# A change to a kernel

A Trainium2 kernel in raw Bass for eight cores. Each change is traced through the code before it is run; then its result is given, and at the end why.

## The inputs

From the reference program:

~~~python
kernel_name = 'mk_seq_postln_d1_jaxref_r4_e8eba2'
~~~

The reference program's inputs, by name, type and shape, before any split over the cores:

~~~text
L0_attn_x: float32 [1, 4096, 512]
L0_attn_Wq: float32 [512, 512]
L0_attn_Wk: float32 [512, 512]
L0_attn_Wv: float32 [512, 512]
L0_attn_Wg: float32 [512, 512]
L0_attn_Wp: float32 [512, 512]
L0_ffn_W_up: float32 [2048, 512]
L0_ffn_W_gate: float32 [2048, 512]
L0_ffn_W_down: float32 [512, 2048]
~~~

## The kernel

This version passes the check below. Parts that the changes do not touch are left out, as marked.

~~~python
from contextlib import ExitStack
import numpy as np
import concourse.bass as bass
import concourse.mybir as mybir
from concourse.alu_op_type import AluOpType as ALU
ACT = mybir.ActivationFunctionType
AX = mybir.AxisListType
F32 = mybir.dt.float32
F32R = mybir.dt.float32r
F16 = mybir.dt.float16
F8 = mybir.dt.float8e4
P = 128
CORES = 8
TOKENS, D, E = 4096, 512, 2048
KT = D // P
ET = E // P
OWN = TOKENS // CORES
TT = OWN // P
PREFIX = (TOKENS - OWN) // P
BLOCK_OF_CORE = (7, 5, 2, 0, 6, 4, 3, 1)
FIRST = 4
PAIRS = (PREFIX - FIRST) // 2
HALF = D // 2
X_SLOTS = 2
KV_SLOTS = 4
T_SLOTS = 4
PIECE = 1024
MATS = 3
PER_MAT = D * E // (P * PIECE)
PIECES = MATS * PER_MAT
# ... lines 31 to 37 stand in the diff
LAST_PARTS = [slice(0, D - P), slice(D - P, D)]
ROW_SCALE = 64.0
H_SCALE = 8.0
RMS_EPS = float(np.finfo(np.float32).eps)
LN_EPS = 1e-5
NORM_FLOOR = 1e-30
QUANT_EPS = 1e-8
V_, K_ = range(2)
UP, GATE = range(2)
PARTS = ((0, 0), (0, 1), (1, 0))
EARLY = [("fv", t) for t in range(FIRST)] + [("fk", t) for t in range(FIRST)]
PLAIN = [(kind, c) for c in range(FIRST, FIRST + 2) for kind in ("pk", "pv")]
OWNED = [(kind, m) for kind in ("k", "v", "q", "g", "s") for m in range(4)]
FULL = EARLY + PLAIN + OWNED
# ... lines 52 to 59 left out
ORDER_FULL = {use: n + 1 for n, use in enumerate(FULL)}
# ... lines 61 to 67 left out
PRODUCTS = ("P1", "P2", "P6", "P7", "P5", "P3", "P4")
A11, A12, A22, S1, S2, S3, S4 = range(7)
T1, T2, T3, T4 = range(4)
# ... lines 71 to 102 left out
def coded(t):
    return CODE_ORDER.index(t) + 1
# ... lines 105 to 116 left out
def build(nc, x_first, x_rows, x_pairs, x_own_t, x_own_rows, w_vk, w_late, w_ffn, out):
    ctx = ExitStack()
    def sem(name):
        return ctx.enter_context(nc.semaphore(name))
    def sb(name, shape, dt, where=ctx):
        return where.enter_context(nc.sbuf_tensor(name, shape, dt))
    def overlay(*lives):
        made = []
        for n, life in enumerate(lives):
            stack = ctx if n == len(lives) - 1 else ExitStack()
            made.append([sb(*buffer, stack) for buffer in life])
            if stack is not ctx:
                stack.close()
        return made
    causal = sb("causal", [P, P], F32)
    ident = sb("ident", [P, P], F32)
    ones = sb("ones", [P, P], F32)
    warm = sb("warm", [P, 1], F32)
    minus_half = sb("minus_half", [P, FIRST], F32)
    minus_one = sb("minus_one", [P, 2], F32)
    norm = sb("norm", [P, PREFIX], F32R)
    rest = sb("rest", [P, PREFIX], F32)
    ident_r = sb("ident_r", [P, P], F32R)
    ssq = sb("ssq", [P, PREFIX], F32)
    rms = sb("rms", [P, PREFIX], F32)
    ssq_own = sb("ssq_own", [P, TT], F32)
    rms_own = sb("rms_own", [P, TT], F32)
    asum = sb("asum", [P, PIECES], F32)
    msum = sb("msum", [P, MATS], F32)
    msum_all = sb("msum_all", [P, MATS], F32)
    scale = sb("scale", [P, MATS], F32)
    thr = sb("thr", [P, MATS], F32)
    nthr = sb("nthr", [P, MATS], F32)
    ffn_scale = sb("ffn_scale", [P, 6], F32)
    stats = sb("stats", [P, TT, 6], F32)
    ln = sb("ln", [P, TT, 2], F32)
    rstd = sb("rstd", [P, TT], F32)
    shift = sb("shift", [P, TT], F32)
    stats2 = sb("stats2", [P, TT + 1, 6], F32)
    ln2 = sb("ln2", [P, TT, 2], F32)
    rstd2 = sb("rstd2", [P, TT], F32)
    (raw_vk, raw_first), (_, stage_e), (codes,) = overlay(
# ... lines 159 to 167 stand in the diff
        [("w_q", [P, 2, KT, D], F32R), ("w_g", [P, 2, KT, D], F32R)],
        [("kv", [P, 2, KT, D], F32R)],
        [("hT", [P, 2, ET, OWN], F16)])
    (rows,), (late,) = overlay(
        [("rows", [P, X_SLOTS, 2, D], F32)],
        [("late", [P, LATE_SLOTS, 2, D], F32)])
# ... lines 174 to 186 stand in the diff
        [("x_odd", [P, 2, 7, HALF], F32R), ("stage_s", [P, PIECE], F32)],
        [("gate_place", [P, KT, OWN], F32), ("stage_c", [P, 2, PIECE], F32)],
        [("gateT", [P, KT, OWN], F32), ("sT", [P, 2, (4 + 3 + 2 + 1) * P], F32R)])
    (u32, y32, yT, silu_u, h32), (kT, v_own), (kv_parts,) = overlay(
        [("u32", [P, TT, D], F32), ("y32", [P, TT, D], F32), ("yT", [P, 2, KT, OWN], F16), ("silu_u", [P, 2, OWN], F32),
# ... lines 192 to 198 stand in the diff
    below = sb("below", [P, PIECE], F16)
# ... lines 200 to 205 stand in the diff
        return x_odd if q % 2 else x_even
    def combined_raw(q):
        return odd_raw if q % 2 else even_raw
    def slot_of_piece(s):
        if s < RESIDENT:
            return stage_r[:, s, :]
        if s < STREAM:
            return stage_e[:, (s - RESIDENT + 2) % SPARE, :]
        if s == STREAM:
            return stage_s[:]
        return stage_d[:] if s == STREAM + 3 else stage_c[:, s - STREAM - 1, :]
    def bank(use):
        kind, n = use
        if kind == "fk":
            return state[n]
        if kind == "fv":
            return work[n]
        if use in PLAIN:
            return work[PLAIN.index(use)]
        return work[(ORDER_OWN[use] + 3) % 4]
    bank_x, bank_z = work[0], work[2]
    def bank_y(q):
        return work[1] if q % 2 else work[3]
    def norm_bank(q):
        return bank_y(q)
    def slot32(use):
        return t32[:, (ORDER_SPLIT[use] - 1) % T_SLOTS, :]
    def columns(use):
        return OWN - P * use[1] if use[0] == "s" else D
    def parts_of(use, part):
# ... lines 236 to 242 left out
        if kind == "s":
            return score_parts(n, part)
        return kv_parts[:, n % KV_SLOTS, kind in ("fv", "pv"), part, :]
    def score_parts(j, part):
        first = sum(OWN - P * i for i in range(j))
        return sT[:, part, first:first + OWN - P * j]
    warm_ready, ones_ready, consts_ready, fill_done = (sem(n) for n in ("warm_ready", "ones_ready", "consts_ready", "fill_done"))
    first_loaded = [sem(f"first_loaded{k}") for k in range(KT)]
    vk_loaded = [[sem(f"vk_loaded{k}_{n}") for n in range(2)] for k in range(KT)]
    x_loaded = [sem(f"x_loaded{s}") for s in range(X_SLOTS)]
    rows_loaded = [sem(f"rows_loaded{s}") for s in range(X_SLOTS)]
    piece_loaded = [sem(f"piece_loaded{s}") for s in range(STREAM + 4)]
    traw_ready, thi_ready, tlo_ready = sem("traw_ready"), sem("thi_ready"), sem("tlo_ready")
    norm_ready, rest_ready, norms_spread, inverse_ready, ident_ready = (sem(n) for n in ("norm_ready", "rest_ready", "norms_spread", "inverse_ready", "ident_ready"))
    x_scaled, combined = sem("x_scaled"), sem("combined")
    product_done, snapshot_taken, quarter_added, quarter_silu = (
        sem(n) for n in ("product_done", "snapshot_taken", "quarter_added", "quarter_silu"))
    late_loaded = [sem(f"late_loaded{s}") for s in range(LATE_SLOTS)]
    rows_own_loaded = sem("rows_own_loaded")
    firsthi_ready, firstlo_ready = sem("firsthi_ready"), sem("firstlo_ready")
    whi_ready, wlo_ready, latehi_ready, latelo_ready = (sem(n) for n in ("whi_ready", "wlo_ready", "latehi_ready", "latelo_ready"))
    ssq_own_ready, ms_own_ready, rms_own_ready, row_spread, rms_row_ready = (
        sem(n) for n in ("ssq_own_ready", "ms_own_ready", "rms_own_ready", "row_spread", "rms_row_ready"))
    bank_full, bank_read, bank_scaled, function_done = (sem(n) for n in ("bank_full", "bank_read", "bank_scaled", "function_done"))
    masked, hi_ready, lo_ready = sem("masked"), sem("hi_ready"), sem("lo_ready")
    ssq_ready, rms_eps_ready, rms_ready = sem("ssq_ready"), sem("rms_eps_ready"), sem("rms_ready")
    xhi_ready, xlo_ready = sem("xhi_ready"), sem("xlo_ready")
    chunk_done, state_done = sem("chunk_done"), sem("state_done")
    abs_done, msum_ready, msum_all_ready, thr_ready = (sem(n) for n in ("abs_done", "msum_ready", "msum_all_ready", "thr_ready"))
    small, scales_ready = sem("small"), sem("scales_ready")
    below_ready, piece_coded = sem("below_ready"), sem("piece_coded")
    kvhi_ready, kvlo_ready = sem("kvhi_ready"), sem("kvlo_ready")
    o_done, gated, oghi_ready, oglo_ready = (sem(n) for n in ("o_done", "gated", "oghi_ready", "oglo_ready"))
# ... lines 276 to 281 stand in the diff
        sem(n) for n in ("z_ready", "stats2_ready", "mean2_ready", "centred", "var2_ready", "rstd2_ready"))
    out_ready, last_half_ready, out_stored = sem("out_ready"), sem("last_half_ready"), sem("out_stored")
    def wait_bank_read(engine, use):
        if use[0] == "n":
            engine.wait_ge(rms_row_ready, 1)
        elif scaled(use):
            engine.wait_ge(bank_scaled, ORDER_COLUMNS[use])
        else:
            engine.wait_ge(bank_read, ORDER_ROWS[use])
    def wait_rows(engine, n):
        engine.wait_ge(rows_loaded[n % X_SLOTS], 16 * (n // X_SLOTS + 1))
# ... lines 293 to 298 left out
    block = ctx.enter_context(nc.Block())
    @block.sync
    def _(sp):
# ... lines 302 to 309 left out
        def load_piece(n):
            t, slot = LOADS[n]
            if earlier_in_slot(n):
                before = earlier_in_slot(n)[-1]
                old = LOADS[before][0]
                if last_load(old) == before:
                    sp.wait_ge(piece_coded, coded(old))
# ... lines 317 to 342 left out
        sp.wait_ge(bank_full, len(EARLY))
# ... lines 344 to 362 left out
        sp.wait_ge(product_done, product(PAIRS - 1, "P4"))
# ... lines 364 to 374 left out
        for tt in range(TT - 1):
            sp.wait_ge(out_ready, tt + 1)
            sp.dma_start(out[tt], y32[:, tt, :]).then_inc(out_stored, 16)
        for done, half in zip(((out_ready, TT), (last_half_ready, 1)), LAST_PARTS):
# ... lines 379 to 382 left out
    def _(pe):
        def passes(dst, lhs, rhs, start, stop):
            for n, (a, b) in enumerate(PARTS):
                mm = pe.matmul(dst, lhs(a), rhs(b), start=start and n == 0, stop=stop and n == 2, skip_group_check=True)
# ... lines 387 to 399 left out
        def early(kind, n, k, parts):
            for t in range(FIRST):
                for a, b in parts:
                    mm = pe.matmul(bank((kind, t))[:], x_early[:, a, k, t * P:(t + 1) * P], w_kv[:, n, b, k, :],
# ... lines 404 to 406 left out
        def project(kind, n, c):
            pe.wait_ge(bank_read, ORDER_ROWS["fv", PLAIN.index((kind, c))])
            for k in range(KT):
                tile = k if c == FIRST else KT + (k + 2) % KT
                block, first = tile // 2, tile % 2 * P
                mm = passes(bank((kind, c))[:], lambda a: x_even[:, a, block, first:first + P],
                            lambda b: w_kv[:, n, b, k, :], k == 0, k == KT - 1)
            mm.then_inc(bank_full, 1)
        def multiply(q, dst, block, other, start=True):
            for k in range(2):
                mm = passes(dst[:], lambda a: x_parts(q)[:, a, block, k * P:(k + 1) * P], lambda b: other(b, k), start and k == 0, k == 1)
# ... lines 418 to 424 left out
        def spread_norms(q):
# ... lines 426 to 433 left out
            for n, c in enumerate(chunks_of(q)):
                mm = pe.matmul(norm_bank(q)[:, n * P:(n + 1) * P], norm[:, c:c + 1].broadcast_to((P, P)), ident_r[:], start=n == 0,
                               stop=True, skip_group_check=True)
            mm.then_inc(norms_spread, 1)
        def add_to_state(c, tiles=range(KT)):
# ... lines 439 to 441 left out
            for t in tiles:
                mm = passes(state[t][:], lambda a: kv_parts[:, c % KV_SLOTS, 0, a, t * P:(t + 1) * P],
# ... lines 444 to 481 left out
        def own_transposed(kind, weight, m, needed=None):
            free_bank((kind, m))
            for k in range(KT):
                if needed is not None and m == 0:
                    pe.wait_ge(latelo_ready, needed + k // 2 + 1)
                mm = passes(bank((kind, m))[:], lambda a: weight[:, a, k, m * P:(m + 1) * P], lambda b: x_own[:, b, k, :],
                            k == 0, k == KT - 1)
            mm.then_inc(bank_full, 1)
        def own_v(t):
            free_bank(("v", t))
            for k in range(KT):
                mm = passes(bank(("v", t))[:], lambda a: x_own[:, a, k, t * P:(t + 1) * P], lambda b: w_kv[:, V_, b, k, :],
                            k == 0, k == KT - 1)
            mm.then_inc(bank_full, 1)
        def scores(j):
            free_bank(("s", j))
            for m in range(KT):
                if j == 0:
                    pe.wait_ge(lo_ready, ORDER_SPLIT["q", m])
                mm = passes(bank(("s", j))[:, 0:OWN - P * j], lambda a: kT[:, a, m, j * P:(j + 1) * P],
# ... lines 502 to 506 left out
        def own_values(m):
            for j in range(TT):
                if m == 0:
                    pe.wait_ge(lo_ready, ORDER_SPLIT["s", j])
                mm = passes(state[m][:, j * P:OWN], lambda a: v_own[:, j, a, m * P:(m + 1) * P],
# ... lines 512 to 514 left out
        for _ in range(WARM_UP):
# ... lines 516 to 542 left out
        for t in range(TT):
            mm = pe.matmul(bank(("n", 0))[:, t * P:(t + 1) * P], rms_own[:, t:t + 1].broadcast_to((P, P)), ident[:], start=t == 0,
                           stop=True, skip_group_check=True)
        mm.then_inc(row_spread, 1)
# ... lines 547 to 565 left out
        def project_out(tt, k):
            mm = passes(work[tt][:], lambda a: ogT[:, a, k, tt * P:(tt + 1) * P], lambda b: w_out[:, b, k, :],
                        k == 0, k == KT - 1)
            if k == KT - 1:
                mm.then_inc(wp_done, 1)
        def transpose_y(tt):
            pe.wait_ge(y_ready, tt + 1)
            for k in range(KT):
                mm = pe.transpose(work[tt][:, k * P:(k + 1) * P], y32[:, tt, k * P:(k + 1) * P], ident[:])
            mm.then_inc(yT_done, 1)
        pe.wait_ge(latelo_ready, LATE)
        for k in range(KT - 1):
            pe.wait_ge(oglo_ready, k + 1)
# ... lines 579 to 581 left out
        pe.wait_ge(oglo_ready, KT)
        for tt in range(2):
# ... lines 584 to 592 left out
        def expand(t, which, first=0, last=TT - 1):
            dst, done = (state[t % 2], up_done) if which == UP else (state[2 + t % 2], gate_done)
            cols = slice(first * P, (last + 1) * P)
            for k in range(KT):
                for part in range(2):
                    mm = pe.matmul(dst[:, cols], codes[:, which * ET + t, k * P:(k + 1) * P], yT[:, part, k, cols],
                                   start=part == 0 and k == 0, stop=part == 1 and k == KT - 1, skip_group_check=True)
            if last == TT - 1:
                mm.then_inc(done, 1)
        def contract(t, dst, tt, cols=slice(0, D)):
            for part in range(2):
                mm = pe.matmul(dst, hT[:, part, t, tt * P:(tt + 1) * P], codes[:, 2 * ET + t, cols],
                               start=t == 0 and part == 0, stop=t == ET - 1 and part == 1, skip_group_check=True)
            if t == ET - 1:
                mm.then_inc(down_done, 1)
        def expand_some(tt, *some):
            pe.wait_ge(yTlo_ready, tt + 1)
            for t, which in some:
                expand(t, which, tt, tt)
        expand_some(0, (0, UP), (0, GATE), (1, UP), (1, GATE))
        transpose_y(2)
        expand_some(1, (0, UP), (0, GATE), (1, UP))
        transpose_y(3)
        expand_some(1, (1, GATE))
        expand_some(2, (0, UP), (0, GATE), (1, UP))
# ... lines 618 to 637 stand in the diff
    @block.scalar
    def _(act):
        def split_early(k):
            act.wait_ge(first_loaded[k], 16)
            act.activation(x_early[:, 0, k, :], raw_first[:, k, :], ACT.Copy).then_inc(firsthi_ready, 1)
            for n in (V_, K_):
                act.wait_ge(vk_loaded[k][n], 16)
                act.activation(w_kv[:, n, 0, k, :], raw_vk[:, k, n, :], ACT.Copy).then_inc(whi_ready, 1)
        def split_late(n):
            wait_late(act, n)
            ks = slice(2 * (n % 2), 2 * (n % 2) + 2)
            if n < WQ:
                act.wait_ge(piece_coded, max(coded(t) for t, slot in LOADS if slot < RESIDENT and last_load(t) == LOADS.index((t, slot))))
                dst = x_own[:, 0, ks, :]
            elif n < WP:
                act.wait_ge(product_done, product(PAIRS - 1, "P4"))
                dst = (w_q if n < WG else w_g)[:, 0, ks, :]
            else:
                act.wait_ge(bank_full, ORDER_FULL["v", TT - 1])
                dst = w_out[:, 0, ks, :]
            act.activation(dst, late[:, n % LATE_SLOTS], ACT.Copy).then_inc(latehi_ready, 1)
        def function_of(use):
            kind, n = use
            if kind == "g":
                wait_bank_read(act, use)
                act.activation(gateT[:, n, :], gateT[:, n, :], ACT.Tanh, scale=0.5).then_inc(function_done, 1)
                return
            e, cols = ORDER_SPLIT[use], columns(use)
            if scaled(use):
                wait_bank_read(act, use)
                act.activation(slot32(use), slot32(use), ACT.Silu).then_inc(function_done, 1)
                act.wait_ge(function_done, ORDER_COLUMNS[use])
            else:
                act.wait_ge(bank_full, ORDER_FULL[use])
                if e > T_SLOTS:
                    act.wait_ge(lo_ready, e - T_SLOTS)
                if kind == "s":
                    act.activation(slot32(use)[:, 0:cols], bank(use)[:, 0:cols], ACT.Copy).then_inc(bank_read, 1)
                    act.wait_ge(masked, n + 1)
                else:
                    act.wait_ge(*((rms_own_ready, 1) if kind == "v" else (rms_ready, 1 if n < FIRST else 2)))
                    norms = rms_own if kind == "v" else rms
                    act.activation(slot32(use), bank(use)[:], ACT.Silu, scale=norms[:, n:n + 1]).then_inc(bank_read, 1)
# ... lines 681 to 687 left out
            elif kind == "q":
                act.wait_ge(product_done, product(PAIRS - 1, "P4"))
            elif kind == "s":
                act.wait_ge(piece_coded, PIECES)
            act.activation(parts_of(use, 0), slot32(use)[:, 0:cols], ACT.Copy).then_inc(hi_ready, 1)
        def silu_of(q, which):
            use = quarters(q)[which]
            act.wait_ge(rest_ready, q)
            if which == V_A:
                act.wait_ge(product_done, product(q, "P3"))
                act.wait_ge(lo_ready, ORDER_SPLIT[use] - T_SLOTS)
                src = bank_y(q)[:]
            else:
                act.wait_ge(quarter_added, added(q, which))
                src = slot32(use)
            act.activation(slot32(use), src, ACT.Silu, scale=rest[:, use[1]:use[1] + 1]).then_inc(quarter_silu, 1)
        def high_of(q, which):
            use = quarters(q)[which]
            act.wait_ge(quarter_silu, quarter(q, which))
            act.wait_ge(chunk_done, use[1] - KV_SLOTS + 1)
            act.activation(parts_of(use, 0), slot32(use), ACT.Copy).then_inc(hi_ready, 1)
        def keep(q, name, dst):
# ... lines 710 to 716 left out
            act.activation(dst[:], bank_y(q)[:], ACT.Copy).then_inc(snapshot_taken, 1)
# ... lines 718 to 823 left out
        for t in range(KT):
            act.wait_ge(state_done, t + 1)
            act.wait_ge(bank_full, ORDER_FULL["q", KT - 1])
            act.activation(kv[:, 0, t, :], state[t][:], ACT.Copy).then_inc(kvhi_ready, 1)
# ... lines 828 to 830 left out
            function_of(("s", j))
        for n in range(2):
            split_late(WP + n)
        for m in range(KT):
            act.wait_ge(gated, m + 1)
            act.activation(ogT[:, 0, m, :], t32[:, m, :], ACT.Copy).then_inc(oghi_ready, 1)
        def norm_y(tt):
            act.wait_ge(shift_ready, tt + 1)
            act.activation(y32[:, tt, :], u32[:, tt, :], ACT.Identity, scale=rstd[:, tt:tt + 1],
                           bias=shift[:, tt:tt + 1]).then_inc(y_ready, 1)
        def high_y(tt):
# ... lines 842 to 858 stand in the diff
        act.activation(last, last, ACT.Copy, scale=rstd2[:, TT - 1:TT]).then_inc(last_half_ready, 1)
    @block.vector
    def _(dve):
        def low_early(k):
            dve.wait_ge(firsthi_ready, k + 1)
            dve.tensor_tensor(x_early[:, 1, k, :], raw_first[:, k, :], x_early[:, 0, k, :].bitcast(F32),
                              ALU.subtract).then_inc(firstlo_ready, 1)
            for n in (V_, K_):
                dve.wait_ge(whi_ready, 2 * k + n + 1)
                dve.tensor_tensor(w_kv[:, n, 1, k, :], raw_vk[:, k, n, :], w_kv[:, n, 0, k, :].bitcast(F32),
                                  ALU.subtract).then_inc(wlo_ready, 1)
        def low_late(n):
            ks = slice(2 * (n % 2), 2 * (n % 2) + 2)
            dst = x_own if n < WQ else w_q if n < WG else w_g if n < WP else w_out
            dve.wait_ge(latehi_ready, n + 1)
            dve.tensor_tensor(dst[:, 1, ks, :], late[:, n % LATE_SLOTS], dst[:, 0, ks, :].bitcast(F32),
                              ALU.subtract).then_inc(latelo_ready, 1)
        def scale_bank(use):
            kind, n = use
            dve.wait_ge(bank_full, ORDER_FULL[use])
            if kind != "g":
                dve.wait_ge(lo_ready, ORDER_SPLIT[use] - T_SLOTS)
            dve.tensor_tensor(gateT[:, n, :] if kind == "g" else slot32(use), bank(use)[:], rms_row[:],
                              ALU.mult).then_inc(bank_scaled, 1)
        def low_part(use):
            kind, n = use
            e, cols = ORDER_SPLIT[use], columns(use)
            if kind == "s":
                wait_bank_read(dve, use)
                diagonal = slot32(use)[:, 0:P]
                dve.tensor_tensor(diagonal, diagonal, causal[:], ALU.mult).then_inc(masked, 1)
            dve.wait_ge(hi_ready, e)
            dve.tensor_tensor(parts_of(use, 1), slot32(use)[:, 0:cols], parts_of(use, 0).bitcast(F32),
                              ALU.subtract).then_inc(lo_ready, 1)
        def low_plain():
            dve.wait_ge(xhi_ready, 1)
            hi = x_even[:, 0, 0:4, :].bitcast(F32)
            dve.tensor_tensor(x_even[:, 1, 0:4, :], x_raw[:, 0].rearrange("p c (b k) t -> p (c b) (k t)", b=2), hi,
                              ALU.subtract).then_inc(xlo_ready, 1)
        def scale_x(q):
# ... lines 899 to 902 left out
            dve.tensor_tensor(raw, raw, norms, ALU.mult).then_inc(x_scaled, 1)
        def combine_x(q):
            raw = x_raw[:, q % X_SLOTS].rearrange("p c k t -> p (c k t)")
            a11, a12, a22, a21 = (raw[:, n * HALF:(n + 1) * HALF] for n in range(4))
            s1, s2, s3, s4 = (combined_raw(q)[:, n - S1, :] for n in (S1, S2, S3, S4))
            if q == 1:
                dve.wait_ge(bank_full, len(EARLY))
            elif q == 2:
                dve.wait_ge(bank_full, len(EARLY) + len(PLAIN))
            else:
                dve.wait_ge(product_done, product(q - 2, "P4"))
            dve.wait_ge(x_scaled, q)
            dve.tensor_tensor(s1, a22, a21, ALU.add).then_inc(combined, 1)
            dve.tensor_tensor(s3, a11, a21, ALU.subtract).then_inc(combined, 1)
            dve.wait_ge(combined, 4 * q - 3)
            dve.tensor_tensor(s2, s1, a11, ALU.subtract).then_inc(combined, 1)
            dve.wait_ge(combined, 4 * q - 1)
            dve.tensor_tensor(s4, a12, s2, ALU.subtract).then_inc(combined, 1)
        def low_x(q):
            dve.wait_ge(xhi_ready, x_split(q) - 1)
            raw = x_raw[:, q % X_SLOTS].rearrange("p c (b k) t -> p (c b) (k t)", b=2)
            dve.tensor_tensor(x_parts(q)[:, 1, 0:3, :], raw[:, 0:3, :], x_parts(q)[:, 0, 0:3, :].bitcast(F32),
                              ALU.subtract).then_inc(xlo_ready, 1)
        def low_combined(q):
            dve.wait_ge(xhi_ready, x_split(q))
            dve.tensor_tensor(x_parts(q)[:, 1, 3:7, :], combined_raw(q)[:], x_parts(q)[:, 0, 3:7, :].bitcast(F32),
                              ALU.subtract).then_inc(xlo_ready, 1)
        def low_t(n):
            dve.wait_ge(traw_ready, 4)
            dve.wait_ge(thi_ready, n + 1)
            dve.tensor_tensor(w_t[:, 1, n], t_raw[:, n], w_t[:, 0, n].bitcast(F32), ALU.subtract).then_inc(tlo_ready, 1)
        def add_up(q, which):
            use = quarters(q)[which]
            kept, src, name = {K_A: (of_p1_p5, bank_x, "P2"), V_B: (of_p1_p5, bank_z, "P7"), K_B: (of_p6, bank_z, "P4")}[which]
            dve.wait_ge(snapshot_taken, snapshot(q, {K_A: "P1", V_B: "P5", K_B: "P6"}[which]))
            dve.wait_ge(product_done, product(q, name))
            dve.wait_ge(lo_ready, ORDER_SPLIT[use] - T_SLOTS)
            dve.tensor_tensor(slot32(use), src[:], kept[:], ALU.add).then_inc(quarter_added, 1)
# ... lines 941 to 1060 left out
        for t in range(KT):
            dve.wait_ge(kvhi_ready, t + 1)
            dve.tensor_tensor(kv[:, 1, t, :], state[t][:], kv[:, 0, t, :].bitcast(F32), ALU.subtract).then_inc(kvlo_ready, 1)
# ... lines 1064 to 1073 left out
        for m in range(KT):
            dve.wait_ge(o_done, m + 1)
            dve.wait_ge(function_done, len(BY_COLUMNS))
            dve.scalar_tensor_tensor(out=t32[:, m, :], in0=gateT[:, m, :], scalar=1.0, in1=state[m][:],
                                     op0=ALU.add, op1=ALU.mult).then_inc(gated, 1)
            dve.wait_ge(oghi_ready, m + 1)
            dve.tensor_tensor(ogT[:, 1, m, :], t32[:, m, :], ogT[:, 0, m, :].bitcast(F32), ALU.subtract).then_inc(oglo_ready, 1)
        def add_residual(tt):
            dve.wait_ge(wp_done, tt + 1)
            dve.scalar_tensor_tensor(out=u32[:, tt, :], in0=work[tt][:], scalar=0.5, in1=rows_own[:, tt, :],
                                     op0=ALU.mult, op1=ALU.add).then_inc(u_ready, 1)
# ... lines 1085 to 1087 left out
            dve.bn_aggr(ln[:, tt, :], stats[:, tt, :]).then_inc(mean_ready, 1)
        def low_y(tt):
            dve.wait_ge(yThi_ready, tt + 1)
            hi = yT[:, 0, :, tt * P:(tt + 1) * P]
            dve.scalar_tensor_tensor(out=yT[:, 1, :, tt * P:(tt + 1) * P], in0=work[tt][:].rearrange("p (k t) -> p k t", k=KT),
                                     scalar=ROW_SCALE, in1=hi, op0=ALU.mult, op1=ALU.subtract).then_inc(yTlo_ready, 1)
        dve.wait_ge(rows_own_loaded, 16)
        for tt in range(3):
            add_residual(tt)
        low_y(0)
        add_residual(3)
# ... lines 1099 to 1106 stand in the diff
                dve.wait_ge(hlo_ready, t)
            dve.scalar_tensor_tensor(out=h32[:], in0=silu_u[:, t % 2, :], scalar=ffn_scale[:, 1:2], in1=state[2 + t % 2][:],
# ... lines 1109 to 1114 stand in the diff
            dve.scalar_tensor_tensor(out=z, in0=src, scalar=ffn_scale[:, 2:3], in1=z,
                                     op0=ALU.mult, op1=ALU.add).then_inc(z_ready, 1)
            dve.wait_ge(z_ready, n + 1)
            dve.bn_stats(stats2[:, n, :], z).then_inc(stats2_ready, 1)
        def norm_out(tt, parts, cols):
            dve.wait_ge(stats2_ready, tt + parts)
            dve.bn_aggr(ln2[:, tt, :], stats2[:, tt:tt + parts, :].rearrange("p n s -> p (n s)")).then_inc(mean2_ready, 1)
            dve.wait_ge(mean2_ready, tt + 1)
            dve.tensor_scalar(ln2[:, tt, 1:2], ln2[:, tt, 1:2], LN_EPS, None, ALU.add).then_inc(var2_ready, 1)
            if cols.stop < D:
                left = y32[:, tt, cols.stop:D]
                dve.tensor_scalar(left, left, ln2[:, tt, 0:1], None, ALU.subtract).then_inc(centred, 1)
            dve.wait_ge(rstd2_ready, tt + 1)
            dve.tensor_scalar(y32[:, tt, cols], y32[:, tt, cols], ln2[:, tt, 0:1], rstd2[:, tt:tt + 1], ALU.subtract,
                              ALU.mult).then_inc(out_ready, 1)
        for tt in range(TT - 1):
            add_ffn(tt, work[tt][:], tt, slice(0, D))
            norm_out(tt, 1, slice(0, D))
        for n, half in enumerate(LAST_PARTS):
            add_ffn(TT - 1 + n, LAST_BANKS[n][:, 0:half.stop - half.start], TT - 1, half)
        norm_out(TT - 1, len(LAST_PARTS), LAST_PARTS[0])
    @block.gpsimd
    def _(pool):
# ... lines 1138 to 1145 left out
        def rms_of(first, last, done):
            cols = slice(first, last)
            pool.wait_ge(ssq_ready, last)
            pool.tensor_scalar(ssq[:, cols], ssq[:, cols], 1.0 / D, RMS_EPS, ALU.mult, ALU.add).then_inc(rms_eps_ready, 1)
            pool.wait_ge(rms_eps_ready, done)
            pool.tensor_tensor(rms[:, cols], ssq[:, cols], minus_half[:, 0:last - first], ALU.pow).then_inc(rms_ready, 1)
        def norms_of(q):
            first, last = FIRST + 2 * q, FIRST + 2 * q + 2
# ... lines 1154 to 1160 left out
            pool.tensor_tensor(rest[:, cols], rest[:, cols], rms[:, cols], ALU.mult).then_inc(rest_ready, 1)
        def combine_weights():
            top, bottom = ([raw_vk[:, 2 * n:2 * n + 2, which, :] for which in (K_, V_)] for n in range(2))
            pool.wait_ge(wlo_ready, 2 * KT)
            t1, t2, t3, t4 = (t_raw[:, n] for n in range(4))
            pool.tensor_tensor(t1, top[1], top[0], ALU.subtract).then_inc(traw_ready, 1)
            pool.tensor_tensor(t3, bottom[1], top[1], ALU.subtract).then_inc(traw_ready, 1)
            rms_of(FIRST, FIRST + 2, 2)
            pool.wait_ge(traw_ready, 1)
            pool.tensor_tensor(t2, bottom[1], t1, ALU.subtract).then_inc(traw_ready, 1)
            norms_of(1)
            pool.wait_ge(traw_ready, 3)
            pool.tensor_tensor(t4, bottom[0], t2, ALU.subtract).then_inc(traw_ready, 1)
# ... lines 1174 to 1177 left out
        rms_of(0, FIRST, 1)
        combine_weights()
        for q in range(2, PAIRS):
            norms_of(q)
            for m in SUMMED_IN:
                if SUMMED_IN[m] + 2 == q:
                    pool.wait_ge(msum_ready, m + 1)
                    pool.partition_all_reduce(msum_all[:, m:m + 1], msum[:, m:m + 1], P, bass.bass_isa.ReduceOp.add).then_inc(msum_all_ready, 1)
        pool.wait_ge(ssq_own_ready, TT)
        pool.tensor_scalar(ssq_own[:], ssq_own[:], 1.0 / D, RMS_EPS, ALU.mult, ALU.add).then_inc(ms_own_ready, 1)
        pool.wait_ge(ms_own_ready, 1)
# ... lines 1189 to 1194 stand in the diff
            pool.wait_ge(var_ready, tt + 1)
# ... lines 1196 to 1201 stand in the diff
    ctx.close()
def kernel(**inputs):
    import concourse.bacc as bacc
    from concourse.bass_utils import run_bass_kernel_spmd
    f = {n: np.asarray(a) for n, a in inputs.items()}
    def contraction_first(w):
        o, i = w.shape
        return w.T.reshape(i // P, P, o).transpose(1, 0, 2)
    w_vk = np.ascontiguousarray(np.stack([contraction_first(f[f"L0_attn_W{n}"]).transpose(1, 0, 2) for n in "vk"], 1))
    w_late = np.ascontiguousarray(np.concatenate(
        [contraction_first(f[f"L0_attn_W{n}"]).reshape(P, KT // 2, 2, D).transpose(1, 0, 2, 3) for n in "qgp"]))
    mats = [contraction_first(f[f"L0_ffn_W_{n}"]).reshape(P, KT, ET, P).transpose(0, 2, 1, 3).reshape(P, PER_MAT, PIECE)
# ... lines 1214 to 1218 left out
    def x_of(block):
        own = x[block * OWN:(block + 1) * OWN]
        earlier = np.zeros((PREFIX * P, D), x.dtype)
        count = block * OWN
        earlier[slice(0, count) if block >= CORES // 2 else slice(PREFIX * P - count, PREFIX * P)] = x[:count]
        first, pairs = earlier[:FIRST * P], earlier[FIRST * P:].reshape(PAIRS, 2, P, KT, P).transpose(0, 4, 1, 3, 2)
        pairs = np.stack([pairs[:, :, 0], pairs[:, :, 1, [2, 3, 0, 1]]], 2)
        return {"x_first": np.ascontiguousarray(first.T.reshape(KT, P, FIRST * P)),
                "x_rows": np.ascontiguousarray(rows_in_pairs(earlier)),
                "x_pairs": np.ascontiguousarray(pairs),
                "x_own_t": np.ascontiguousarray(own.T.reshape(KT // 2, 2, P, OWN).transpose(0, 2, 1, 3)),
                "x_own_rows": np.ascontiguousarray(own.reshape(TT, P, D).transpose(1, 0, 2))}
    in_maps = [{**x_of(block), "w_vk": w_vk, "w_late": w_late, "w_ffn": w_ffn} for block in BLOCK_OF_CORE]
# ... lines 1232 to 1238 left out
~~~

## The check

Each version is built for the chip and then run in the instruction-level simulator with its race detector on. The run must end, and the outputs must be finite and agree with the reference within bounds. A version can fail by a data race, a semaphore race, a deadlock, NaN or inf, wrong values, a read of memory that it has not written, or a refusal by the build. The simulator fills memory that was never written with NaN and refuses most reads of bytes that still belong to an earlier tile. The race detector takes semaphore waits and drains, with what follows from them, as order. Queue order serves between TensorE's matmuls and transposes, except in the row-tile case below; on another engine it does not order a compute instruction's write after an earlier compute instruction's read, whatever the distance. It also counts as data races, when nothing orders them, two engines on one PSUM bank and 32-partition quadrant, reads included; two matmuls from different row tiles of one tiling mode into one bank and quadrant; and two Pool instructions in which different Q7 cores both read or both write the same 16 partitions, the cores being counted from each operand's start partition. A wait on an engine's compute instruction covers its earlier compute instructions. Most reads of SBUF or PSUM bytes last written under another tensor's name are refused, padding included.

## Change 1, to the kernel above

~~~diff
--- before.py
+++ after.py
@@ -31,7 +31,10 @@
 RESIDENT = 4
 SPARE = 4
 WARM_UP = 9
-TAIL = 8
+TAIL = 11
+WHOLE = 4
+FFN_PAIRS = (ET - WHOLE) // 2
+CONTRACT_IN = {0: 0, 1: 1, 2: 2, 4: 3, FFN_PAIRS: 4}
 LATE_SLOTS = 2
 XO, WQ, WG, WP = 0, 2, 4, 6
 LATE = 8
@@ -159,9 +162,11 @@
         [("raw_vk", [P, KT, 2, D], F32), ("raw_first", [P, KT, FIRST * P], F32)],
         [("codes_first", [P, PER_MAT, PIECE], F8), ("stage_e", [P, SPARE, PIECE], F32)],
         [("codes", [P, MATS * ET, D], F8)])
-    (w_kv,), (ogT, w_out) = overlay(
+    (w_kv,), (ogT, w_out), (u_pair, g_pair, h_pair, of_f1, of_f6, of_f5) = overlay(
         [("w_kv", [P, 2, 2, KT, D], F32R)],
-        [("ogT", [P, 2, KT, OWN], F32R), ("w_out", [P, 2, KT, D], F32R)])
+        [("ogT", [P, 2, KT, OWN], F32R), ("w_out", [P, 2, KT, D], F32R)],
+        [("u_pair", [P, 2, 2, OWN], F32), ("g_pair", [P, 2, 2, OWN], F32), ("h_pair", [P, 2, OWN], F32), ("of_f1", [P, D], F32),
+         ("of_f6", [P, 2, D], F32), ("of_f5", [P, D], F32)])
     (_, t_raw), (w_t,), (w_q, w_g), (kv,), (hT,) = overlay(
         [("w_t_high", [P, 4, 2, D], F32), ("t_raw", [P, 4, 2, D], F32)],
         [("w_t", [P, 2, 4, 2, D], F32R)],
@@ -174,13 +179,15 @@
     (x_raw,), (rows_own,) = overlay(
         [("x_raw", [P, X_SLOTS, 2, KT, P], F32)],
         [("rows_own", [P, TT, D], F32)])
-    (_, even_raw), (x_even,), (qT,) = overlay(
+    (_, even_raw), (x_even,), (qT,), (y_columns, y_t) = overlay(
         [("x_even_rest", [P, 10, HALF], F32), ("even_raw", [P, 4, HALF], F32)],
         [("x_even", [P, 2, 7, HALF], F32R)],
-        [("qT", [P, 2, KT, OWN], F32R)])
-    (stage_r,), (x_own,) = overlay(
+        [("qT", [P, 2, KT, OWN], F32R)],
+        [("y_columns", [P, KT, OWN], F32), ("y_t", [P, 2, 4, 2, HALF], F16)])
+    (stage_r,), (x_own,), (s_codes,) = overlay(
         [("stage_r", [P, RESIDENT, PIECE], F32)],
-        [("x_own", [P, 2, KT, OWN], F32R)])
+        [("x_own", [P, 2, KT, OWN], F32R)],
+        [("s_codes", [P, 4, ET - WHOLE, HALF], F8)])
     (x_early,), (_, odd_raw), (x_odd, stage_s), (_, stage_c), (gateT, sT) = overlay(
         [("x_early", [P, 2, KT, FIRST * P], F32R)],
         [("x_odd_rest", [P, 10, HALF], F32), ("odd_raw", [P, 4, HALF], F32)],
@@ -192,7 +199,7 @@
          ("h32", [P, OWN], F32)],
         [("kT", [P, 2, KT, OWN], F32R), ("v_own", [P, TT, 2, D], F32R)],
         [("kv_parts", [P, KV_SLOTS, 2, 2, D], F32R)])
-    t32 = sb("t32", [P, T_SLOTS, D], F32)
+    (y_t_raw,), (t32,) = overlay([("y_t_raw", [P, 4, 2, HALF], F32)], [("t32", [P, T_SLOTS, D], F32)])
     (of_p1_p5, of_p6), (stage_d,) = overlay(
         [("of_p1_p5", [P, D], F32), ("of_p6", [P, D], F32)],
         [("stage_d", [P, PIECE], F32)])
@@ -200,6 +207,9 @@
     (magnitudes,), (rms_row,) = overlay([("magnitudes", [P, PIECE], F16)], [("rms_row", [P, OWN], F32)])
     state = [ctx.enter_context(nc.psum_tensor(f"state{t}", [P, D], F32)) for t in range(4)]
     work = [ctx.enter_context(nc.psum_tensor(f"work{t}", [P, D], F32)) for t in range(4)]
+    def ffn_banks(s):
+        return state[2 * (s % 2)], state[2 * (s % 2) + 1]
+    ffn_bank_x = work[TT - 1]
     first_late_code = last_load(LATE_CODES[1])
     LAST_BANKS = (work[TT - 1], state[0])
     def x_parts(q):
@@ -276,6 +286,12 @@
     wp_done, u_ready, stats_ready, mean_ready, var_ready, rstd_ready, shift_ready, y_ready = (
         sem(n) for n in ("wp_done", "u_ready", "stats_ready", "mean_ready", "var_ready", "rstd_ready", "shift_ready", "y_ready"))
     yT_done, yThi_ready, yTlo_ready = sem("yT_done"), sem("yThi_ready"), sem("yTlo_ready")
+    y_copied, y_combined, y_thi_ready, y_tlo_ready, s_codes_ready = (
+        sem(n) for n in ("y_copied", "y_combined", "y_thi_ready", "y_tlo_ready", "s_codes_ready"))
+    ffn_done = {name: sem(f"ffn_done_{name}") for name in PRODUCTS}
+    ffn_kept = {name: sem(f"ffn_kept_{name}") for name in ("P1", "P6", "P5")}
+    up0_added, gate1_added, gate0_added, up0_silu, up1_silu = (
+        sem(n) for n in ("up0_added", "gate1_added", "gate0_added", "up0_silu", "up1_silu"))
     up_done, gate_done, down_done = sem("up_done"), sem("gate_done"), sem("down_done")
     silu_ready, h_ready, hhi_ready, hlo_ready = (sem(n) for n in ("silu_ready", "h_ready", "hhi_ready", "hlo_ready"))
     z_ready, stats2_ready, mean2_ready, centred, var2_ready, rstd2_ready = (
@@ -618,20 +634,89 @@
         expand_some(3, (0, UP), (0, GATE))
         expand_some(2, (1, GATE))
         expand_some(3, (1, UP), (1, GATE))
-        for t in range(ET):
-            if t + 2 < ET:
-                pe.wait_ge(h_ready, t + 1)
-                for which in (UP, GATE):
-                    expand(t + 2, which)
-            if t < ET - TAIL:
+        for t in range(WHOLE - 2):
+            pe.wait_ge(h_ready, t + 1)
+            for which in (UP, GATE):
+                expand(t + 2, which)
+        def ffn_multiply(s, name, dst, block, other, start=True):
+            for n in range(2):
+                for k in range(2):
+                    for part in range(2):
+                        first = n == 0 and k == 0 and part == 0
+                        mm = pe.matmul(dst[:, n * HALF:(n + 1) * HALF], block(WHOLE + 2 * s + n, k), other(part, k),
+                                       start=start and first, stop=k == 1 and part == 1, skip_group_check=True)
+            mm.then_inc(ffn_done[name], 1)
+        def code_block(which, half):
+            return lambda t, k: codes[:, which * ET + t, (2 * half + k) * P:(2 * half + k + 1) * P]
+        def code_sum(n):
+            return lambda t, k: s_codes[:, n - S1, t - WHOLE, k * P:(k + 1) * P]
+        def y_block(half, tokens):
+            return lambda part, k: yT[:, part, 2 * half + k, tokens * HALF:(tokens + 1) * HALF]
+        def y_sum(n):
+            return lambda part, k: y_t[:, part, n, k, :]
+        def ffn_first(s):
+            y, _ = ffn_banks(s)
+            if s < 2:
+                pe.wait_ge(*((silu_ready, WHOLE - 1) if s == 0 else (h_ready, WHOLE - 1)))
+            else:
+                pe.wait_ge(up1_silu, s - 1)
+            ffn_multiply(s, "P1", y, code_block(UP, 0), y_block(0, 0))
+        def ffn_second(s):
+            y, z = ffn_banks(s)
+            if s == 0:
+                pe.wait_ge(y_copied, TT)
+            else:
+                pe.wait_ge(up0_added, s)
+            ffn_multiply(s, "P2", ffn_bank_x, code_block(UP, 1), y_block(1, 0))
+            pe.wait_ge(s_codes_ready, 4 * (s + 1))
+            pe.wait_ge(y_tlo_ready, 1)
+            pe.wait_ge(ffn_kept["P1"], s + 1)
+            ffn_multiply(s, "P6", y, code_sum(S2), y_sum(T2), start=False)
+        def ffn_third(s):
+            _, z = ffn_banks(s)
+            pe.wait_ge(y_tlo_ready, 2)
+            if s < 2:
+                pe.wait_ge(*((silu_ready, WHOLE) if s == 0 else (h_ready, WHOLE)))
+            else:
+                pe.wait_ge(gate0_added, s - 1)
+            ffn_multiply(s, "P7", z, code_sum(S3), y_sum(T3))
+        def ffn_fourth(s):
+            y, _ = ffn_banks(s)
+            pe.wait_ge(ffn_kept["P6"], s + 1)
+            ffn_multiply(s, "P5", y, code_sum(S1), y_sum(T1), start=False)
+        def ffn_fifth(s):
+            y, _ = ffn_banks(s)
+            pe.wait_ge(ffn_kept["P5"], s + 1)
+            ffn_multiply(s, "P3", y, code_sum(S4), y_block(1, 1), start=False)
+        def ffn_sixth(s):
+            _, z = ffn_banks(s)
+            pe.wait_ge(gate1_added, s + 1)
+            ffn_multiply(s, "P4", z, code_block(GATE, 1), y_sum(T4), start=False)
+        for s in range(FFN_PAIRS + 1):
+            if s < FFN_PAIRS:
+                ffn_first(s)
+            if s:
+                ffn_fourth(s - 1)
+            if s in CONTRACT_IN:
+                t = CONTRACT_IN[s]
                 pe.wait_ge(hlo_ready, t + 1)
                 for tt in range(TT - 1):
                     contract(t, work[tt][:], tt)
+            if s < FFN_PAIRS:
+                ffn_second(s)
+            if s:
+                ffn_fifth(s - 1)
+            if s < FFN_PAIRS:
+                ffn_third(s)
+            if s:
+                ffn_sixth(s - 1)
         for tt in range(TT - 1):
             for t in range(ET - TAIL, ET):
                 if tt == 0:
                     pe.wait_ge(hlo_ready, t + 1)
                 contract(t, work[tt][:], tt)
+        pe.wait_ge(up0_added, FFN_PAIRS)
+        pe.wait_ge(up1_silu, FFN_PAIRS)
         for dst, half in zip(LAST_BANKS, LAST_PARTS):
             for t in range(ET):
                 contract(t, dst[:, 0:half.stop - half.start], TT - 1, half)
@@ -842,17 +927,67 @@
             act.wait_ge(yT_done, tt + 1)
             act.activation(yT[:, 0, :, tt * P:(tt + 1) * P], work[tt][:].rearrange("p (k t) -> p k t", k=KT), ACT.Copy,
                            scale=ROW_SCALE).then_inc(yThi_ready, 1)
+        def copy_y(tt):
+            act.activation(y_columns[:, :, tt * P:(tt + 1) * P], work[tt][:].rearrange("p (k t) -> p k t", k=KT), ACT.Copy).then_inc(y_copied, 1)
+        def high_y_t(n):
+            act.wait_ge(y_combined, 3 + n)
+            act.activation(y_t[:, 0, 2 * n:2 * n + 2], y_t_raw[:, 2 * n:2 * n + 2], ACT.Copy, scale=ROW_SCALE).then_inc(y_thi_ready, 1)
         for tt in range(TT):
             norm_y(tt)
             high_y(tt)
+            copy_y(tt)
         act.wait_ge(scales_ready, 3)
-        for t in range(ET):
+        for t in range(WHOLE):
             act.wait_ge(up_done, t + 1)
             if t >= 2:
                 act.wait_ge(h_ready, t - 1)
             act.activation(silu_u[:, t % 2, :], state[t % 2][:], ACT.Silu, scale=ffn_scale[:, 0:1]).then_inc(silu_ready, 1)
             act.wait_ge(h_ready, t + 1)
             act.activation(hT[:, 0, t, :], h32[:], ACT.Copy).then_inc(hhi_ready, 1)
+            if t < 2:
+                high_y_t(t)
+        def ffn_keep(s, name):
+            act.wait_ge(ffn_done[name], s + 1)
+            if name == "P1":
+                dst = of_f1[:]
+                if s:
+                    act.wait_ge(up0_added, s)
+            elif name == "P6":
+                dst = of_f6[:, s % 2]
+                if s > 1:
+                    act.wait_ge(gate0_added, s - 1)
+            else:
+                dst = of_f5[:]
+                if s:
+                    act.wait_ge(gate1_added, s)
+            act.activation(dst, ffn_banks(s)[0][:], ACT.Copy).then_inc(ffn_kept[name], 1)
+        def silu_up0(s):
+            act.wait_ge(up0_added, s + 1)
+            u = u_pair[:, s % 2, :, 0:HALF]
+            act.activation(u, u, ACT.Silu, scale=ffn_scale[:, 0:1]).then_inc(up0_silu, 1)
+        def silu_up1(s):
+            act.wait_ge(ffn_done["P3"], s + 1)
+            if s > 1:
+                act.wait_ge(h_ready, WHOLE + 2 * (s - 1))
+            act.activation(u_pair[:, s % 2, :, HALF:D], ffn_banks(s)[0][:].rearrange("p (n t) -> p n t", n=2), ACT.Silu,
+                           scale=ffn_scale[:, 0:1]).then_inc(up1_silu, 1)
+        def high_pair(s):
+            act.wait_ge(h_ready, WHOLE + 2 * (s + 1))
+            act.activation(hT[:, 0, WHOLE + 2 * s:WHOLE + 2 * s + 2, :], h_pair[:], ACT.Copy).then_inc(hhi_ready, 2)
+        for s in range(FFN_PAIRS + 1):
+            if s < FFN_PAIRS:
+                ffn_keep(s, "P1")
+            if s:
+                ffn_keep(s - 1, "P5")
+            if s > 1:
+                high_pair(s - 2)
+            if s < FFN_PAIRS:
+                ffn_keep(s, "P6")
+            if s:
+                silu_up1(s - 1)
+            if s < FFN_PAIRS:
+                silu_up0(s)
+        high_pair(FFN_PAIRS - 1)
         last = y32[:, TT - 1, LAST_PARTS[1]]
         act.wait_ge(centred, 1)
         act.wait_ge(rstd2_ready, TT)
@@ -1099,8 +1234,24 @@
         low_y(1)
         low_y(2)
         low_y(3)
+        def combine_y():
+            dve.wait_ge(y_copied, TT)
+            dve.wait_ge(oglo_ready, KT)
+            (b11, b12), (b21, b22) = ([y_columns[:, 2 * half:2 * half + 2, t * HALF:(t + 1) * HALF] for t in range(2)] for half in range(2))
+            t1, t2, t3, t4 = (y_t_raw[:, n] for n in range(4))
+            dve.tensor_tensor(t1, b12, b11, ALU.subtract).then_inc(y_combined, 1)
+            dve.tensor_tensor(t3, b22, b12, ALU.subtract).then_inc(y_combined, 1)
+            dve.wait_ge(y_combined, 1)
+            dve.tensor_tensor(t2, b22, t1, ALU.subtract).then_inc(y_combined, 1)
+            dve.wait_ge(y_combined, 3)
+            dve.tensor_tensor(t4, b21, t2, ALU.subtract).then_inc(y_combined, 1)
+        def low_y_t(n):
+            dve.wait_ge(y_thi_ready, n + 1)
+            dve.scalar_tensor_tensor(out=y_t[:, 1, 2 * n:2 * n + 2], in0=y_t_raw[:, 2 * n:2 * n + 2], scalar=ROW_SCALE,
+                                     in1=y_t[:, 0, 2 * n:2 * n + 2], op0=ALU.mult, op1=ALU.subtract).then_inc(y_tlo_ready, 1)
+        combine_y()
         dve.wait_ge(scales_ready, 3)
-        for t in range(ET):
+        for t in range(WHOLE):
             dve.wait_ge(silu_ready, t + 1)
             dve.wait_ge(gate_done, t + 1)
             if t:
@@ -1109,6 +1260,45 @@
                                      op0=ALU.mult, op1=ALU.mult).then_inc(h_ready, 1)
             dve.wait_ge(hhi_ready, t + 1)
             dve.tensor_tensor(hT[:, 1, t, :], h32[:], hT[:, 0, t, :], ALU.subtract).then_inc(hlo_ready, 1)
+            if t < 2:
+                low_y_t(t)
+        def in_two(ap):
+            return ap.rearrange("p (n t) -> p n t", n=2)
+        def add_up0(s):
+            dve.wait_ge(ffn_kept["P1"], s + 1)
+            dve.wait_ge(ffn_done["P2"], s + 1)
+            dve.tensor_tensor(u_pair[:, s % 2, :, 0:HALF], in_two(ffn_bank_x[:]), in_two(of_f1[:]), ALU.add).then_inc(up0_added, 1)
+        def add_gate1(s):
+            dve.wait_ge(ffn_kept["P5"], s + 1)
+            dve.wait_ge(ffn_done["P7"], s + 1)
+            dve.tensor_tensor(g_pair[:, s % 2, :, HALF:D], in_two(ffn_banks(s)[1][:]), in_two(of_f5[:]), ALU.add).then_inc(gate1_added, 1)
+        def add_gate0(s):
+            dve.wait_ge(ffn_kept["P6"], s + 1)
+            dve.wait_ge(ffn_done["P4"], s + 1)
+            dve.tensor_tensor(g_pair[:, s % 2, :, 0:HALF], in_two(ffn_banks(s)[1][:]), in_two(of_f6[:, s % 2]), ALU.add).then_inc(gate0_added, 1)
+        def hidden(s):
+            dve.wait_ge(up0_silu, s + 1)
+            dve.wait_ge(up1_silu, s + 1)
+            dve.wait_ge(gate0_added, s + 1)
+            dve.wait_ge(gate1_added, s + 1)
+            if s:
+                dve.wait_ge(hlo_ready, WHOLE + 2 * s)
+            dve.scalar_tensor_tensor(out=h_pair[:], in0=u_pair[:, s % 2], scalar=ffn_scale[:, 1:2], in1=g_pair[:, s % 2],
+                                     op0=ALU.mult, op1=ALU.mult).then_inc(h_ready, 2)
+        def low_pair(s):
+            ts = slice(WHOLE + 2 * s, WHOLE + 2 * s + 2)
+            dve.wait_ge(hhi_ready, WHOLE + 2 * (s + 1))
+            dve.tensor_tensor(hT[:, 1, ts, :], h_pair[:], hT[:, 0, ts, :], ALU.subtract).then_inc(hlo_ready, 2)
+        for s in range(FFN_PAIRS + 2):
+            if s > 1:
+                add_gate0(s - 2)
+                hidden(s - 2)
+            if 0 < s <= FFN_PAIRS:
+                add_gate1(s - 1)
+            if s < FFN_PAIRS:
+                add_up0(s)
+            if s > 1:
+                low_pair(s - 2)
         def add_ffn(n, src, tt, cols):
             z = y32[:, tt, cols]
             dve.wait_ge(down_done, n + 1)
@@ -1189,6 +1379,21 @@
         pool.tensor_tensor(rms_own[:], ssq_own[:], minus_half[:], ALU.pow).then_inc(rms_own_ready, 1)
         pool.wait_ge(msum_ready, MATS)
         pool.partition_all_reduce(msum_all[:, MATS - 1:MATS], msum[:, MATS - 1:MATS], P, bass.bass_isa.ReduceOp.add).then_inc(msum_all_ready, 1)
+        def combine_codes(s):
+            ts = slice(WHOLE + 2 * s, WHOLE + 2 * s + 2)
+            (a11, a12), (a21, a22) = ([codes[:, which * ET + ts.start:which * ET + ts.stop, half * HALF:(half + 1) * HALF] for half in range(2)]
+                                      for which in (UP, GATE))
+            s1, s2, s3, s4 = (s_codes[:, n, 2 * s:2 * s + 2, :] for n in range(4))
+            pool.tensor_tensor(s1, a21, a22, ALU.add, saturate=False).then_inc(s_codes_ready, 1)
+            pool.tensor_tensor(s3, a11, a21, ALU.subtract, saturate=False).then_inc(s_codes_ready, 1)
+            pool.wait_ge(s_codes_ready, 4 * s + 1)
+            pool.tensor_tensor(s2, s1, a11, ALU.subtract, saturate=False).then_inc(s_codes_ready, 1)
+            pool.wait_ge(s_codes_ready, 4 * s + 3)
+            pool.tensor_tensor(s4, a12, s2, ALU.subtract, saturate=False).then_inc(s_codes_ready, 1)
+        pool.wait_ge(piece_coded, coded(9))
+        pool.wait_ge(bank_full, ORDER_FULL["g", KT - 1])
+        for s in range(FFN_PAIRS - 2):
+            combine_codes(s)
         for tt in range(TT):
             pool.wait_ge(mean_ready, tt + 1)
             pool.tensor_scalar(ln[:, tt, 1:2], ln[:, tt, 1:2], LN_EPS, None, ALU.add).then_inc(var_ready, 1)
@@ -1196,6 +1401,8 @@
             pool.tensor_tensor(rstd[:, tt:tt + 1], ln[:, tt, 1:2], minus_half[:, 0:1], ALU.pow).then_inc(rstd_ready, 1)
             pool.wait_ge(rstd_ready, tt + 1)
             pool.tensor_scalar(shift[:, tt:tt + 1], ln[:, tt, 0:1], rstd[:, tt:tt + 1], -1.0, ALU.mult, ALU.mult).then_inc(shift_ready, 1)
+        for s in range(FFN_PAIRS - 2, FFN_PAIRS):
+            combine_codes(s)
         for tt in range(TT):
             pool.wait_ge(var2_ready, tt + 1)
             pool.tensor_tensor(rstd2[:, tt:tt + 1], ln2[:, tt, 1:2], minus_half[:, 0:1], ALU.pow).then_inc(rstd2_ready, 1)
~~~

### Trace

1. The hunks in order.
- Constants: `TAIL = 11`, `WHOLE = 4`, `FFN_PAIRS = 6`, and `CONTRACT_IN = {0:0, 1:1, 2:2, 4:3, 6:4}`.
- Overlays: `u_pair`, `g_pair`, `h_pair`, `of_f1`, `of_f6`, `of_f5` go over `ogT`/`w_out`. `y_columns`, `y_t` go over `qT`. `s_codes` goes over `x_own`. `y_t_raw` goes under `t32`.
- Banks: `ffn_banks(s)` gives state 0/1 or 2/3, and `ffn_bank_x = work[3]`.
- New semaphores for copies, combinations, products and kept values.
- PE: four whole tiles, then six pairs as seven-product multiplications.
- ACT: `copy_y`, `high_y_t`, and the keeps and silus of the pairs.
- DVE: `combine_y`, `low_y_t`, the adds, `hidden`, `low_pair`.
- Pool: `combine_codes`, split around the rstd loop.

2. Sizes. `y_columns` is 4·512·4 = 8192 bytes and `y_t` is 2·4·2·256·2 = 8192, together 16384, equal to `qT`. `s_codes` is 4·12·256 = 12288, under the 16384 of `x_own`. The pair buffers are 8192+8192+4096+2048+4096+2048 = 28672, under the 32768 of `ogT`+`w_out`. `y_t_raw` is 8192, equal to `t32`. No growth.

3. Algebra. Bank y holds P1, then +P6, +P5, +P3, and the last is up for tokens half 1. Up for half 0 is `of_f1` (P1) plus P2. Gate for half 1 is `of_f5` (P1+P6+P5) plus P7. Gate for half 0 is `of_f6` (P1+P6) plus P7+P4, with `t4 = b21 - t2`, the sign that lets P4 be added. With S1=a21+a22, S2=S1-a11, S3=a11-a21, S4=a12-S2 these are the right blocks. If the codes are ternary, the sums stay within ±4, exact in fp8; the coding lines are left out. The values look right.

4. Accumulation flags. P1 has `start=True` only at n=0, k=0, part=0. It clears the whole bank's bits, so the n=1 columns overwrite first and then add. P6, P5 and P3 use `start=False`, so they add. P7 starts bank z and P4 adds to it. This matches the Trainium skill's PSUM page on one first_mm per bank and disjoint columns.

5. Overlay order. `s_codes` is written after `bank_full` reaches the last "g" projection, the last reader of `x_own` in `OWNED`. `y_t_raw` is written after `dve.wait_ge(oglo_ready, KT)`, whose DVE instructions come after ACT's reads of `t32`. `y_columns` is written after `yT_done`, which follows the score matmuls on PE. Whether `coded(9)` covers the codes of UP pieces 2–7 and GATE pieces 10–15 rests on `CODE_ORDER`, which is left out.

6. `copy_y`, tt = 0. Does another engine use `work[0]` meanwhile? ACT runs `norm_y(0)`, then `high_y(0)`: it waits `yT_done >= 1`, reads `work[0]`, and increments `yThi_ready` to 1. Next comes `copy_y(0)`, which has no wait at all and reads `work[tt][:].rearrange(...)` across all partitions. DVE runs `low_y(0)`: `dve.wait_ge(yThi_ready, tt + 1)`, then a `scalar_tensor_tensor` with `in0=work[tt][:]`, also across all partitions. Both become ready at the completion of `high_y(0)`.

7. Is there an order the other way round, or an earlier one? For `copy_y(0)` to come before `low_y(0)`, DVE would need a wait on something ACT increments at or after `copy_y(0)`. `y_copied` is waited on by DVE only in `combine_y`, after `low_y(3)`. For `low_y(0)` to come first, ACT would need `yTlo_ready` or something after it before `copy_y(0)`, and no wait stands there. The same holds for tt = 1 and 2. For tt = 3, `add_residual(3)` lies before `low_y(1)` and adds no link to `copy_y(3)`. The lines of `high_y` and `low_y` are fully printed. So ACT and DVE read one bank, all four quadrants, with nothing between them. The PSUM page says ScalarE-read against VectorE-read on one bank and quadrant raises the collision, and the check counts it as a data race.

8. Do later writes to those banks follow the copies? `contract(0)` into `work[0..2]` waits `hlo_ready >= 1`, which follows `hhi_ready`, an ACT instruction after every `copy_y`. P2 into `work[3]` waits `y_copied >= 4`. Both close.

9. PE pair loop, first trips. s=0: P1 in state0 waits `silu_ready >= 3` (tile 2 read). P7 in state1 waits `silu_ready >= 4`. s=1: state2 waits `h_ready >= 3` and state3 waits `h_ready >= 4`. s=2: state0 again waits `up1_silu >= 1`, state1 waits `gate0_added >= 1`. Work[3] at s waits `up0_added >= s`. Each reader is covered.

10. Liveness. DVE at s=2 does `add_gate0(0)`, then `hidden(0)`, which waits `up1_silu >= 1`. ACT gives that in its s=1 trip, before `high_pair(0)` at s=2. PE `fourth(1)` needs `ffn_kept["P6"] >= 2`, also from ACT's s=1 trip. `h_ready` steps 4, 6, …, 16 and `hlo_ready` likewise; the contraction of tile 4 at s=6 needs 5, met by 6. The tail covers t = 5..15. No cycle appears in these trips.

11. Slot reuse on DVE. `add_up0(2)` writes `u_pair[:, 0, :, 0:HALF]`, which `hidden(0)` read just before on the same engine. Which wait lies between? `ffn_kept["P1"] >= 3` comes from an ACT keep that waited `up0_added >= 2`, older than `hidden(0)`, and ACT's `high_pair(0)` stands after it. `ffn_done["P2"] >= 3` follows `up0_added >= 2` too. `add_gate1(1)` waits on P5 and P7 of pair 1, which do not depend on `h_ready >= 6`. Queue order on DVE does not order a write after an earlier read here, so this is a second unordered pair, met later.

12. Forecast. Shapes, values and liveness hold as far as printed. The first fault expected is the ACT read by `copy_y(0)` against the DVE read by `low_y(0)` in bank `work[0]`; the missing order holds on every schedule. The `u_pair` write-after-read comes after it and falls in the same class. The version is expected to be refused for a data race.

Verdict before the run: it fails with a data race (chance of passing: 4 in 100).

### Result

The version failed with a data race.

~~~text
RaceCondition: Single-core race (core 0)
WRITE(stage_r) without proper synchronization with prior op READ(x_early) which is DVE instruction #5, but this WRITE is only synchronized with DVE instructions through #2. The current op is SDMA packets on HWDGE queue of SP (qSPDynamicHW) engines 0,1,2,3,4,5,6,7,8,9,10,11,12,13,14,15 (#21 on engine 0).
Prior Instruction I-3550 : DVE TensorTensor wait:S[firsthi_ready]>=1 out=[dt.float32r@x_early_set+2048:[[4096, 128], [1, 512]]] in=[dt.float32@raw_first_set:[[2048, 128], [1, 512]], dt.float32@x_early_set:[[4096, 128], [1, 512]]] op=AluOpType.subtract  update:S[firstlo_ready]++1
Current Instruction I-75 :  SP DMACopy out=[dt.float32@stage_r_set+3072:[[4096, 128], [1, 1024]]] in=[dt.float32@w_ffn_set+393216:[[1024, 128], [1, 1024]]] queue=qSPDynamicHW mode=Copy oob_is_err=True cce_op=AluOpType.bypass single_packet=False ant_dge_precooked=True  update:S[piece_loaded3]+=16
~~~

## Trying a fix

`overlay` closes every life but the last, so only the last one reserves space. `s_codes` reserves 4·12·256 = 12288 bytes, while `stage_r` and `x_own` take 16384. `x_early` therefore starts 12288 bytes in, at element 3072 of `stage_r`. The DMA into `stage_r`+3072 (I-75) overwrites part 0 of `x_early`, which DVE I-3550 reads. The pair life has the same slip: 28672 bytes after lives of 32768. Each largest life must stand last; reordering needs no filler. The other changed overlays end in a largest life. Steps 6, 7 and 11 found two more missing orders. `copy_y` needs `low_y`'s count, and placing the copies after the loop keeps that wait from standing before the next `norm_y`. `add_up0(s)` needs `hidden(s - 2)`'s count of `h_ready`, `WHOLE + 2 * (s - 1)`.

~~~diff
--- before.py
+++ after.py
@@ -163,9 +163,9 @@
         [("codes_first", [P, PER_MAT, PIECE], F8), ("stage_e", [P, SPARE, PIECE], F32)],
         [("codes", [P, MATS * ET, D], F8)])
-    (w_kv,), (ogT, w_out), (u_pair, g_pair, h_pair, of_f1, of_f6, of_f5) = overlay(
+    (u_pair, g_pair, h_pair, of_f1, of_f6, of_f5), (w_kv,), (ogT, w_out) = overlay(
+        [("u_pair", [P, 2, 2, OWN], F32), ("g_pair", [P, 2, 2, OWN], F32), ("h_pair", [P, 2, OWN], F32), ("of_f1", [P, D], F32),
+         ("of_f6", [P, 2, D], F32), ("of_f5", [P, D], F32)],
         [("w_kv", [P, 2, 2, KT, D], F32R)],
-        [("ogT", [P, 2, KT, OWN], F32R), ("w_out", [P, 2, KT, D], F32R)],
-        [("u_pair", [P, 2, 2, OWN], F32), ("g_pair", [P, 2, 2, OWN], F32), ("h_pair", [P, 2, OWN], F32), ("of_f1", [P, D], F32),
-         ("of_f6", [P, 2, D], F32), ("of_f5", [P, D], F32)])
+        [("ogT", [P, 2, KT, OWN], F32R), ("w_out", [P, 2, KT, D], F32R)])
     (_, t_raw), (w_t,), (w_q, w_g), (kv,), (hT,) = overlay(
         [("w_t_high", [P, 4, 2, D], F32), ("t_raw", [P, 4, 2, D], F32)],
@@ -185,8 +185,8 @@
         [("qT", [P, 2, KT, OWN], F32R)],
         [("y_columns", [P, KT, OWN], F32), ("y_t", [P, 2, 4, 2, HALF], F16)])
-    (stage_r,), (x_own,), (s_codes,) = overlay(
+    (s_codes,), (stage_r,), (x_own,) = overlay(
+        [("s_codes", [P, 4, ET - WHOLE, HALF], F8)],
         [("stage_r", [P, RESIDENT, PIECE], F32)],
-        [("x_own", [P, 2, KT, OWN], F32R)],
-        [("s_codes", [P, 4, ET - WHOLE, HALF], F8)])
+        [("x_own", [P, 2, KT, OWN], F32R)])
     (x_early,), (_, odd_raw), (x_odd, stage_s), (_, stage_c), (gateT, sT) = overlay(
         [("x_early", [P, 2, KT, FIRST * P], F32R)],
@@ -929,4 +929,5 @@
                            scale=ROW_SCALE).then_inc(yThi_ready, 1)
         def copy_y(tt):
+            act.wait_ge(yTlo_ready, tt + 1)
             act.activation(y_columns[:, :, tt * P:(tt + 1) * P], work[tt][:].rearrange("p (k t) -> p k t", k=KT), ACT.Copy).then_inc(y_copied, 1)
         def high_y_t(n):
@@ -936,4 +937,5 @@
             norm_y(tt)
             high_y(tt)
+        for tt in range(TT):
             copy_y(tt)
         act.wait_ge(scales_ready, 3)
@@ -1266,4 +1268,6 @@
             return ap.rearrange("p (n t) -> p n t", n=2)
         def add_up0(s):
+            if s > 1:
+                dve.wait_ge(h_ready, WHOLE + 2 * (s - 1))
             dve.wait_ge(ffn_kept["P1"], s + 1)
             dve.wait_ge(ffn_done["P2"], s + 1)
~~~

Both overlays again reserve 16384 and 32768 bytes, as before the change, so later buffers return to their places. The moved copies wait only for `low_y`, whose inputs ACT has already supplied, and the wait in `add_up0` names an earlier DVE instruction, so neither should deadlock. The risk left is whether `coded(9)` covers every code that Pool reads before the rstd loop, since `CODE_ORDER` is left out, and whether the fp8 sums hold their values on Pool. Chance of passing: 66 in 100.

The patched version passed the check.

The pass bears out the overlay repair. It does not show that the waits in `copy_y` and `add_up0` were needed, since no run tested them alone, and the patched version was not run on a chip. The overlay hunks cure the reported fault and keep the whole change. Moving the copies behind the loop puts them after every `norm_y` and `high_y` in ACT's queue. Inside the loop, `norm_y(1)` would have stood behind a wait for `low_y(0)`, which DVE issues after `add_residual(2)` and so after the third projection.

## Why change 1 failed

The deciding rule comes from the code line `stack = ctx if n == len(lives) - 1 else ExitStack()`: the next buffer starts where the last life ends, so the last life must be at least as large as every earlier one. Before the change `x_own` equalled `stage_r`, and `ogT` with `w_out` equalled `w_kv`. The message shows the piece load synchronized with DVE only through instruction #2, while the read of `x_early` is #5. With disjoint buffers, as before the change, the two need no order. A chip would be harmed: two live tensors share bytes, and the DMA's write into `stage_r` can destroy data of `x_early` that is still to be read (not run).

The trace in hindsight. The outcome was forecast rightly, by another cause than the one reported. Step 2 computed the sizes correctly but closed on "No growth", where the shortfall of the last lives was the fault.

Step 12 is false in "The first fault expected is the ACT read by `copy_y(0)`": the DMA write into `stage_r` slot 3 is met first. Its "Shapes, values and liveness hold as far as printed" also misses that two last lives are too short.

The unordered reads of steps 6 and 7 and the `u_pair` reuse of step 11 stand in the printed lines, and the check counts both as races. The message does not report them, and the patched version orders both. Step 5 left `CODE_ORDER` open; the pass suggests that wait suffices. Step 3 assumed ternary codes.

To carry over. When a life is added to a stacked overlay that keeps only its last entry allocated, compare the last life's bytes with the largest earlier one; a smaller last life makes the following buffers overlap the earlier ones.
